# A change to a kernel

A Trainium2 kernel in Tile. Each change is traced through the code before it is run; then its result is given, and at the end why.

## The inputs

From the reference program:

~~~python
kernel_name = 'mk_adj_preln_d4_adj_128_52b722'
~~~

The reference program's inputs, by name, type and shape:

~~~text
x: float32 [3327, 128]
adj: float32 [3327, 3327]
L0_gnn_Wq: float32 [1024, 128]
L0_gnn_Wk: float32 [1024, 128]
L0_gnn_Wv: float32 [1024, 128]
L0_gnn_Wo: float32 [128, 1024]
L1_gnn_embed: float32 [128, 128]
L1_gnn_layer: float32 [256, 128]
L1_gnn_embed_bias: float32 [128]
L1_gnn_layer_bias: float32 [128]
L2_gnn_weight: float32 [128, 128]
L2_gnn_bias: float32 [128]
L3_gnn_W_in: float32 [128, 128]
L3_gnn_W_out: float32 [128, 128]
~~~

## The kernel

This version passes the check below. Parts that the changes do not touch are left out, as marked.

~~~python
from collections import deque
from contextlib import ExitStack
import concourse.bass as bass
import concourse.tile as tile
from concourse import mybir
from concourse._compat import with_exitstack
from concourse.bass import ds
from concourse.masks import make_identity
F32 = mybir.dt.float32
F32R = mybir.dt.float32r
I32 = mybir.dt.int32
AF = mybir.ActivationFunctionType
ALU = mybir.AluOpType
AX = mybir.AxisListType
PSUM = bass.MemoryType.PSUM
DRAM = bass.MemoryType.DRAM
P = 128
N = 3327
D = 128
H = 8
HD = D * H
NT = 26
NP = NT * P
NQ = NT // 2
HALF = NQ * P
KW = HALF // 4
HEADS = D
GN = HEADS * N
GP = GN + 4 * P
NC = 7
CW = 476
AW = 19 * NT
NG = HEADS // 4
HALF_SCALE = 0.5 * D ** -0.5
BOUND_MAX = 10.0
NOTHING = -1.0e30
LN_EPS = 1e-5
# ... lines 38 to 42 left out
def rows_of(t):
    return P - 1 if t == NT - 1 else P
def tiles_of(b):
    return range(4 * b, min(4 * b + 4, NT))
def pieces(m):
    return [(0, 112), (112, m)] if m == P - 1 else [(0, m)]
def width_of(c):
    return min(CW, N + 1 - c * CW)
def squares_of(c):
    return 0 if c < 0 else -(-min(CW * (c + 1), NP) // P)
@with_exitstack
def gnn_kernel(ctx: ExitStack, tc: tile.TileContext, x, adj, Wq, Wk, Wv, Wo, embed, layer,
               embed_bias, layer_bias, weight, bias, W_in, W_out, out):
    nc = tc.nc
    dram = ctx.enter_context(tc.tile_pool(name="dram", bufs=1, space=DRAM))
    const = ctx.enter_context(tc.tile_pool(name="const", bufs=1))
    ident = const.tile([P, P], F32, name="ident")
    make_identity(nc, ident)
    adjT = dram.tile([NP, NP], F32, name="adjT")
    by_key = adjT.rearrange("(r p q) n -> r q p n", r=2, q=NQ)
    v_d = dram.tile([NP, HD], F32, name="v_d")
    n2_d = {s: dram.tile([GP], F32, name=f"n2{s}_d") for s in "qk"}
    qS_d = dram.tile([2, H, GP], F32, name="qS_d")
    kS_d = dram.tile([2, H, GP], F32, name="kS_d")
    oT_d = dram.tile([H + 1, GP], F32, name="oT_d")
    rowmax_d = dram.tile([4, NP], F32, name="rowmax_d")
    bound_d = dram.tile([NP], F32, name="bound_d")
    shift_d = dram.tile([HEADS, NP], F32, name="shift_d")
    bmax = const.tile([P, NT], F32, name="bmax")
    def load_x(pool):
        xs = pool.tile([P, NT, D], F32, name="xs")
        nc.vector.memset(xs[96:P, NT - 1, :], 0.0)
        for p0, p1 in pieces(P - 1):
            nc.sync.dma_start(xs[p0:p1], x[p0 * NT:p1 * NT].rearrange("(p t) d -> p t d", t=NT))
        nc.sync.dma_start(xs[P - 1:P, 0:NT - 1, :],
                          x[(P - 1) * NT:N].rearrange("(p t) d -> p t d", p=1))
        return xs
    copies = [0]
    def evac(o, i, scale=None):
        copies[0] += 1
        if copies[0] % 2:
            if scale is None:
                nc.scalar.copy(o, i)
            else:
                nc.scalar.activation(o, i, AF.Copy, scale=scale)
        elif scale is None:
            nc.vector.tensor_copy(o, i)
        else:
            nc.vector.tensor_scalar(o, i, scale, None, op0=ALU.mult)
    def over_d(s):
        return s.unsqueeze(2).to_broadcast([P, NT, D])
    def over_t(v):
        return v.unsqueeze(1).to_broadcast([P, NT, D])
    class Small:
        def __init__(self, pool, pre):
            self.pool, self.pre, self.n = pool, pre, 0
        def new(self):
            self.n += 1
            return self.pool.tile([P, NT], F32, name=f"{self.pre}{self.n}")
        def tt(self, a, b, op):
            o = self.new()
            nc.vector.tensor_tensor(o, a, b, op=op)
            return o
        def mul(self, a, b):
            return self.tt(a, b, ALU.mult)
        def add(self, a, b):
            return self.tt(a, b, ALU.add)
        def ts(self, a, s1, op0, s2=None, op1=None):
            o = self.new()
            if op1 is None:
                nc.vector.tensor_scalar(o, a, s1, None, op0=op0)
            else:
                nc.vector.tensor_scalar(o, a, s1, s2, op0=op0, op1=op1)
            return o
        def recip(self, a):
            o = self.new()
            nc.vector.reciprocal(o, a)
            return o
        def div(self, a, b):
            return self.mul(a, self.recip(b))
        def act(self, a, f):
            o = self.new()
            nc.scalar.activation(o, a, f)
            return o
        def sqrt(self, a):
            v = self.ts(a, 1e-30, ALU.max)
            s = self.act(v, AF.Sqrt)
            return self.ts(self.add(s, self.div(v, s)), 0.5, ALU.mult)
        def artanh(self, a, top):
            v = self.ts(a, top, ALU.min)
            v2 = self.mul(v, v)
            s = self.ts(v2, 1.0 / 13.0, ALU.mult, 1.0 / 11.0, ALU.add)
            for k in (9.0, 7.0, 5.0, 3.0, 1.0):
                s = self.ts(self.mul(s, v2), 1.0 / k, ALU.add)
            s = self.mul(s, v)
            r = self.div(self.ts(v, 1.0, ALU.add), self.ts(v, -1.0, ALU.mult, 1.0, ALU.add))
            g = self.ts(self.act(r, AF.Ln), 0.5, ALU.mult)
            small = self.ts(v, 0.25, ALU.is_lt)
            return self.add(g, self.mul(small, self.tt(s, g, ALU.subtract)))
    def sumsq(sm, a, tmp):
        nc.scalar.activation(tmp, a, AF.Square)
        o = sm.new()
        nc.vector.tensor_reduce(o, tmp, axis=AX.X, op=ALU.add)
        return o
    def normed(sm, xs, h, tmp):
        s = sm.new()
        nc.vector.tensor_reduce(s, xs, axis=AX.X, op=ALU.add)
        mean = sm.ts(s, 1.0 / D, ALU.mult)
        nc.vector.tensor_tensor(h, xs, over_d(mean), op=ALU.subtract)
        var = sm.ts(sumsq(sm, h, tmp), 1.0 / D, ALU.mult, LN_EPS, ALU.add)
        r = sm.recip(sm.sqrt(var))
        nc.vector.tensor_tensor(h, h, over_d(r), op=ALU.mult)
        nc.vector.tensor_scalar(h, h, 0.0, None, op0=ALU.max)
    def transposed(psum, src, dst):
        for c in range(7):
            ps = psum.tile([P, 4, P], F32, name="ps_t")
            ts = tiles_of(c)
            for t in ts:
                nc.tensor.transpose(ps[:, t - 4 * c, :], src[:, t, :], ident)
            evac(dst[:, ts[0] * P:(ts[-1] + 1) * P],
                 ps[:, :len(ts), :].rearrange("p a b -> p (a b)"))
    def weight_T(pool, psum, w, name, order=None, scale=None):
        k = w.shape[0] // P
        raw = pool.tile([P, k, P], F32, name="w_raw", bufs=2)
        nc.sync.dma_start(raw, w.rearrange("(k p) d -> p k d", p=P))
        wt = pool.tile([P, k * P], F32, name=name)
        for k0 in range(0, k, 4):
            m = min(4, k - k0)
            ps = psum.tile([P, 4, P], F32, name="ps_t")
# ... lines 172 to 174 left out
            if order == "by element":
                i0, n = k0 * P // H, m * P // H
                evac(wt.rearrange("f (e i) -> f i e", e=H)[:, i0:i0 + n, :],
                     full.rearrange("f (i e) -> f i e", e=H), scale)
            else:
                evac(wt[:, k0 * P:(k0 + m) * P], full, scale)
        return wt
    def places(tensor, t0, nt, n_el, offset=0):
        return bass.AP(tensor=tensor.tensor, offset=tensor.offset + offset + t0 * P,
                       ap=[[NT * P, P], [GP, n_el], [1, nt * P]])
    class Square:
        def __init__(self, pool, s, r):
            self.pool, self.s, self.r = pool, s, r
        def load(self):
            s, r = self.s, self.r
            self.rows = self.pool.tile([P, 4, KW], F32, name="rows")
            whole = 4 if (s + 1) * P <= N else 3
            if whole < 4:
                nc.gpsimd.memset(self.rows[:, 3, :], 0.0)
            for i in range(4):
                w = KW - (r == 1 and i == 3)
                at = adj.offset + s * P * N + r * HALF + i * KW
                nc.sync.dma_start(self.rows[32 * i:32 * i + 32, 0:whole, :w], bass.AP(
                    tensor=adj.tensor, offset=at, ap=[[N, 32], [32 * N, whole], [1, w]]))
                if whole < 4:
                    m = N - s * P - 96
                    nc.sync.dma_start(self.rows[32 * i:32 * i + m, 3, :w], bass.AP(
                        tensor=adj.tensor, offset=at + 96 * N, ap=[[N, m], [1, w]]))
            if r:
                nc.gpsimd.memset(self.rows[96:P, :, KW - 1:KW], NOTHING)
            self.cols = self.pool.tile([P, NQ, P], F32, name="cols")
        def turn(self, j):
            nc.vector.transpose(self.cols[:, :, 32 * j:32 * j + 32],
                                self.rows[:, j, :].rearrange("p (x q) -> p q x", q=NQ))
        def store(self):
            nc.sync.dma_start(by_key[self.r].rearrange("q p n -> p q n")[:, :, self.s * P:(self.s + 1) * P],
                              self.cols)
        def largest(self, rm, j):
            nc.vector.tensor_reduce(rm[:, self.r, j:j + 1], self.rows[:, j, :], axis=AX.X, op=ALU.max)
    class Bound:
        def __init__(self, pool, s):
            self.pool, self.s = pool, s
            self.rm = pool.tile([P, 2, 4], F32, name=f"rm{s % 4}")
        def gather(self):
            nc.vector.tensor_tensor(self.rm[:, 0, :], self.rm[:, 0, :], self.rm[:, 1, :], op=ALU.max)
            for i in range(4):
                nc.sync.dma_start(rowmax_d[i, self.s * P:(self.s + 1) * P].rearrange("(j x) -> x j", x=32),
                                  self.rm[32 * i:32 * i + 32, 0, :])
        def back(self):
            self.four = self.pool.tile([P, 4], F32, name=f"four{self.s % 4}")
            nc.sync.dma_start(self.four, rowmax_d[:, self.s * P:(self.s + 1) * P].rearrange("i p -> p i"))
        def finish(self):
            b = self.pool.tile([P, 1], F32, name=f"b{self.s % 4}")
            nc.vector.tensor_reduce(b, self.four, axis=AX.X, op=ALU.max)
            nc.vector.tensor_tensor(b, b, bmax[:, self.s:self.s + 1], op=ALU.add)
            nc.sync.dma_start(bound_d[self.s * P:(self.s + 1) * P].unsqueeze(1), b)
    def squares(pool, s, small):
        b = Bound(small, s)
        for r in range(2):
            q = Square(pool, s, r)
            q.load()
            for j in range(4):
                q.turn(j)
            q.store()
            for j in range(4):
                q.largest(b.rm, j)
        return b
    def head_rows(tensor):
        return bass.AP(tensor=tensor.tensor, offset=tensor.offset, ap=[[N, HEADS], [1, N]])
    with tc.tile_pool(name="a1", bufs=1) as a1, tc.tile_pool(name="a2", bufs=2) as a2, \
            tc.tile_pool(name="a4", bufs=4) as a4, tc.tile_pool(name="a_t", bufs=1) as a_t, \
            tc.tile_pool(name="a_ps", bufs=6, space=PSUM) as a_ps, \
            tc.tile_pool(name="c_ps", bufs=1, space=PSUM) as c_ps:
# ... lines 248 to 250 left out
        h = a1.tile([P, NT, D], F32, name="h")
        tmp = a1.tile([P, NT, D], F32, name="tmp")
        hT = a1.tile([P, NP], F32, name="hT")
        normed(Small(a1, "s"), xs, h, tmp)
        transposed(a_ps, h, hT)
        ends = a1.tile([H + 1, P], F32, name="ends")
        nc.vector.memset(ends, 1.0)
        nc.vector.memset(ends[:H], 0.0)
        nc.gpsimd.dma_start(oT_d[:, GN:GN + P], ends)
        def projected(s, t, b):
            ps = a_ps.tile([P, 4 * P], F32, name="ps_t")
            nc.tensor.matmul(ps, hT[:, t * P:(t + 1) * P], w_t[s][:, b * 512:(b + 1) * 512], start=True, stop=True)
            return ps
        bounds = []
        for t0 in range(0, NT, 2):
            for s, to in (("q", qS_d), ("k", kS_d)):
                st = {i: a2.tile([P, H, 2 * P], F32R, name=f"st_{s}{i}") for i in range(2)}
                n2 = a2.tile([P, 2, P], F32, name=f"n2{s}")
                for i in range(2):
                    t = t0 + i
                    sq = a4.tile([P, H, P], F32, name="sq")
                    for b in range(2):
                        ps = projected(s, t, b)
                        by_e = ps.rearrange("p (e i) -> p e i", e=4)
                        part = (slice(None), slice(4 * b, 4 * b + 4), slice(i * P, (i + 1) * P))
                        nc.scalar.copy(st[0][part], by_e)
                        nc.vector.tensor_tensor(st[1][part], by_e, st[0][part].bitcast(F32), op=ALU.subtract)
                        nc.scalar.activation(sq[:, 4 * b:4 * b + 4, :], by_e, AF.Square)
                    for m in (4, 2, 1):
                        nc.gpsimd.tensor_tensor(n2[:, i:i + 1, :] if m == 1 else sq[:, 0:m, :],
                                                sq[:, 0:m, :], sq[:, m:2 * m, :], op=ALU.add)
                for half in range(2):
                    nc.sync.dma_start(places(to, t0, 2, H, half * H * GP), st[half].bitcast(F32))
                nc.gpsimd.dma_start(bass.AP(tensor=n2_d[s].tensor, offset=n2_d[s].offset + t0 * P,
                                            ap=[[NT * P, P], [1, 2 * P]]), n2.rearrange("p t i -> p (t i)"))
            if t0 % 6 == 0 and len(bounds) < squares_of(0):
                bounds.append(squares(a_t, len(bounds), a1))
                bounds[-1].gather()
        def bound_scores():
            kn = tmp.rearrange("p t d -> p (t d)")
            nc.sync.dma_start(kn[:, :N], head_rows(n2_d["k"]))
            km2 = a1.tile([P, 1], F32, name="km2")
            nc.vector.tensor_reduce(km2, kn[:, :N], axis=AX.X, op=ALU.max)
            qn = h.rearrange("p t d -> p (t d)")
            nc.gpsimd.memset(qn[:, N:NP], 0.0)
            nc.sync.dma_start(qn[:, :N], head_rows(n2_d["q"]))
            nc.vector.tensor_scalar(qn, qn, km2[:, 0:1], 1e-30, op0=ALU.mult, op1=ALU.max)
            b2 = a1.tile([P, NT], F32, name="b2")
            for b in range(7):
                ts = tiles_of(b)
                ps = a_ps.tile([P, 4, P], F32, name="ps_t")
                for t in ts:
                    nc.tensor.transpose(ps[:, t - 4 * b, :], qn[:, t * P:(t + 1) * P], ident)
                nc.vector.tensor_reduce(b2[:, ts[0]:ts[-1] + 1], ps[:, :len(ts), :], axis=AX.X, op=ALU.max)
            nc.scalar.activation(bmax, b2, AF.Sqrt)
            for b in bounds:
                b.back()
                b.finish()
            fm = a1.tile([P, 1], F32, name="fm")
            nc.vector.tensor_reduce(fm, bmax, axis=AX.X, op=ALU.max)
            ps = c_ps.tile([P, P], F32, name="ps_k")
            nc.tensor.transpose(ps[:1, :], fm, ident)
            fm1 = a1.tile([1, 1], F32, name="fm1")
            nc.vector.tensor_reduce(fm1, ps[:1, :], axis=AX.X, op=ALU.max)
            wide = const.tile([1, 1], I32, name="wide")
            nc.vector.tensor_scalar(wide, fm1, BOUND_MAX, None, op0=ALU.is_gt)
            return wide
        v_rows = v_d.rearrange("(p t) d -> p t d", t=NT)
        for t0 in range(0, NT, 2):
            if t0 == 12:
                wide = bound_scores()
            sv = a2.tile([P, 2, HD], F32, name="st_v")
            for i in range(2):
                for b in range(2):
                    evac(sv[:, i, b * 512:(b + 1) * 512], projected("v", t0 + i, b))
            nc.gpsimd.dma_start(v_rows[:, t0:t0 + 2], sv)
    oT_heads = oT_d[:, 0:GN].rearrange("e (d n) -> e d n", n=N)
    with tc.tile_pool(name="d1", bufs=1) as d1, tc.tile_pool(name="d2", bufs=2) as d2, \
            tc.tile_pool(name="d_ps", bufs=2, space=PSUM) as d_ps:
        loose = nc.values_load(wide[0:1, 0:1], min_val=0, max_val=1)
        def whole(src, w, name):
            o = d2.tile([H, 2, w], F32, name=name)
            nc.sync.dma_start(o, src.rearrange("i e n -> e i n"))
            nc.vector.tensor_tensor(o[:, 0], o[:, 0], o[:, 1], op=ALU.add)
            return o[:, 0]
        def part_of(tensor, d, c0, w, name):
            return whole(tensor[:, :, 0:GN].rearrange("i e (d n) -> i e d n", n=N)[
                :, :, ds(d, 1), c0:c0 + w].rearrange("i e a n -> i e (a n)"), w, name)
        with tc.If(loose > 0):
            for s in range(squares_of(0), NT):
                squares(d2, s, d2)
            for t in range(NT):
                m = rows_of(t)
                ar = d1.tile([P, N], F32, name="ar")
                nc.sync.dma_start(ar[:m], adj[t * P:t * P + m, :])
                with tc.For_i(0, HEADS, 1) as d:
                    kh = part_of(kS_d, d, 0, N, "kh")
                    qh = part_of(qS_d, d, t * P, m, "qh")
                    mx = d2.tile([P, 7], F32, name="mx")
                    for b in range(7):
                        w = min(512, N - 512 * b)
                        ps = d_ps.tile([P, 512], F32, name="ps_x")
                        nc.tensor.matmul(ps[:m, :w], qh, kh[:, 512 * b:512 * b + w], start=True, stop=True)
                        sc = d2.tile([P, 512], F32, name="sc")
                        nc.vector.tensor_tensor(sc[:m, :w], ps[:m, :w], ar[:m, 512 * b:512 * b + w], op=ALU.add)
                        nc.vector.tensor_reduce(mx[:m, b:b + 1], sc[:m, :w], axis=AX.X, op=ALU.max)
                    m1 = d2.tile([P, 1], F32, name="m1")
                    nc.vector.tensor_reduce(m1[:m], mx[:m], axis=AX.X, op=ALU.max)
                    nc.sync.dma_start(
                        shift_d[ds(d, 1), t * P:t * P + m].rearrange("a n -> (a n)").unsqueeze(1), m1[:m])
            for c in range(NC):
                c0 = c * CW
                w = min(CW, N - c0)
                ac = d1.tile([P, NT, CW], F32, name="ac")
                for t in range(NT):
                    nc.sync.dma_start(ac[:, t, :w], by_key[t // NQ, t % NQ, :, c0:c0 + w])
                with tc.For_i(0, HEADS, 1) as d:
                    kh = part_of(kS_d, d, 0, N, "kh")
                    qh = part_of(qS_d, d, c0, w, "qc")
                    mb = d2.tile([P, CW], F32, name="mb")
                    nc.sync.dma_start(mb[:, :w], shift_d[ds(d, 1), c0:c0 + w].to_broadcast([P, w]))
                    vh = d2.tile([P, NT, H], F32, name="vh")
                    for r in range(2):
                        nc.sync.dma_start(
                            vh[:, r * NQ:(r + 1) * NQ, :].rearrange("p t e -> p (t e)"), bass.AP(
                                tensor=v_d.tensor, offset=v_d.offset + r * HALF * H,
                                ap=[[N * H, HEADS], [NQ * H, P], [1, NQ * H]])[ds(d, 1)].rearrange("a p x -> (a p) x"))
                    va = d2.tile([P, NT, H + 1], F32, name="va")
                    nc.vector.memset(va, 1.0)
                    nc.vector.tensor_copy(va[:, :, 0:H], vh)
                    po = d_ps.tile([P, CW], F32, name="po_x")
                    for t in range(NT):
                        m = rows_of(t)
                        s = d_ps.tile([P, 4 * P], F32, name="ps_y")
                        k0 = t // NQ * HALF + t % NQ
                        nc.tensor.matmul(s[:m, :w], kh[:, k0:k0 + (m - 1) * NQ + 1:NQ], qh, start=True, stop=True)
                        ex = d2.tile([P, CW], F32, name="ex")
                        nc.vector.tensor_tensor(ex[:m, :w], s[:m, :w], ac[:m, t, :w], op=ALU.add)
                        nc.vector.tensor_tensor(ex[:m, :w], ex[:m, :w], mb[:m, :w], op=ALU.subtract)
                        nc.scalar.activation(ex[:m, :w], ex[:m, :w], AF.Exp, scale=2.0)
                        nc.tensor.matmul(po[:H + 1, :w], va[:m, t, :], ex[:m, :w],
                                         start=(t == 0), stop=(t == NT - 1))
                    oh = d2.tile([H + 1, CW], F32, name="oh")
                    nc.vector.tensor_copy(oh[:, :w], po[:H + 1, :w])
                    nc.sync.dma_start(oT_heads[:, ds(d, 1), c0:c0 + w].rearrange("e a n -> e (a n)"), oh[:, :w])
    with tc.tile_pool(name="e1", bufs=1) as e1, tc.tile_pool(name="e_adj", bufs=30) as e_adj, \
            tc.tile_pool(name="e2", bufs=2) as e2, tc.tile_pool(name="e_e", bufs=1) as e_e, \
            tc.tile_pool(name="e_t", bufs=1) as e_t, \
            tc.tile_pool(name="e_ps", bufs=1, space=PSUM) as e_ps:
        KT = [e1.tile([P, 3, HALF], F32R, name=f"KT{i}") for i in range(2)]
        QS = [e1.tile([P, 4, CW], F32R, name=f"QS{i}") for i in range(2)]
        VA = [e1.tile([P, NT, 4, H + 1], F32, name=f"VA{i}") for i in range(2)]
        seen = e1.tile([P, 3], F32, name="seen")
        S = [e_ps.tile([P, 3 if i == 0 else 2, 512], F32, name=f"S{i}") for i in range(3)]
        po = e_ps.tile([P, 512], F32, name="po")
        def load_qk(c, g):
            b = (c * NG + g) % 2
            w, c0 = width_of(c), c * CW
            for j in range(4):
                d = 4 * g + j
                k0, nk = max(0, j - 1), 1 if j in (0, 3) else 2
                q_d = qS_d[:, :, d * N + c0:d * N + c0 + w].rearrange("i e n -> (i e) n")
                for r in range(2):
                    r0 = 64 * r + 32 * (1 - j % 2)
                    k_d = kS_d[:, :, d * N + r * HALF:d * N + (r + 1) * HALF].rearrange("i e n -> (i e) n")
                    for i in range(2):
                        nc.sync.dma_start(KT[b][r0 + 16 * i:r0 + 16 * i + 16, k0:k0 + nk, :].bitcast(F32),
                                          k_d.unsqueeze(1).to_broadcast([16, nk, HALF]))
                    nc.sync.dma_start(QS[b][r0:r0 + 16, j, :w].bitcast(F32), q_d)
                    for i in range(2):
                        nc.sync.dma_start(QS[b][r0 + 16 + 8 * i:r0 + 24 + 8 * i, j, :w].bitcast(F32),
                                          q_d[8 - 8 * i:16 - 8 * i])
        def negate_q(c, g):
            b, w = (c * NG + g) % 2, width_of(c)
            for j in range(3):
                for r in range(2):
                    r0 = 64 * r + 32 * (1 - j % 2)
                    nc.gpsimd.tensor_scalar(QS[b][r0:r0 + 32, j + 1, :w], QS[b][r0:r0 + 32, j, :w].bitcast(F32),
                                            -1.0, 0.0, op0=ALU.mult, op1=ALU.add)
        def load_v(c, g):
            v = e2.tile([P, 4, NT * H], F32, name="VR", bufs=1)
            for r in range(2):
                nc.sync.dma_start(v[:, :, r * NQ * H:(r + 1) * NQ * H], bass.AP(
                    tensor=v_d.tensor, offset=v_d.offset + (4 * g * N + r * HALF) * H,
                    ap=[[NQ * H, P], [N * H, 4], [1, NQ * H]]))
            return v
        def spread_v(c, g, v):
            nc.gpsimd.tensor_copy(VA[(c * NG + g) % 2][:, :, :, 0:H], v.rearrange("p j (t e) -> p t j e", e=H))
        def all_here(c, g):
            return nc.gpsimd.tensor_copy(seen, KT[(c * NG + g) % 2][:, :, 0].bitcast(F32))
        def load_adj(c, t, shift):
            a = e_adj.tile([P, CW], F32, name="a")
            w = width_of(c)
            nc.sync.dma_start(a[:, :w], by_key[t % 2, t // 2, :, c * CW:c * CW + w])
            nc.gpsimd.tensor_tensor(a[:, :w], a[:, :w], shift[:, :w], op=ALU.subtract)
            return a
        def load_shift(c):
            s = e2.tile([P, CW], F32, name="shb", bufs=1)
            nc.sync.dma_start(s[:, :width_of(c)], bound_d[c * CW:c * CW + width_of(c)].unsqueeze(0)
                              .to_broadcast([P, width_of(c)]))
            return s
        with tc.If(loose < 1), tc.manual_schedule():
            for i in range(2):
                nc.gpsimd.memset(VA[i], 1.0)
            zero = e1.tile([32, 512], F32, name="zero")
            nc.vector.memset(zero, 0.0)
            for i in range(2):
                nc.vector.memset(QS[i][:, 0, :].bitcast(F32), 0.0)
            for bank in [s[:, i, :] for s in S for i in range(s.shape[1])] + [po]:
                nc.tensor.matmul(bank, zero[:, :P], zero, start=True, stop=True)
            pairs = [(c, g, q) for c in range(NC) for g in range(NG) for q in range(NQ)]
            n = len(pairs)
            adj_of, shift_of, v_of, e_of, here = {}, {}, {}, {}, {}
            def banks(u):
                return [2 * (u // 3 % 2), 1] if u % 3 == 0 else [0, 1]
            touched = [deque(maxlen=12) for i in range(3)]
            last = {}
            after = mybir.DependencyInfo(mybir.DependencyClass.Sync, mybir.DependencyReason.DATA)
            def touch(u, rows, x):
                of = {banks(u)[r] for r in rows}
                for y, other in touched[u % 3]:
                    if not of & other and x.ins.engine != y.ins.engine:
                        tc.declare_no_dep(x.ins, y.ins, reason="other banks")
                for i in of:
                    if (u % 3, i) in last:
                        tc.add_manual_dep(x.ins, last[u % 3, i].ins.name, after, reason="the same bank")
                    last[u % 3, i] = x
                touched[u % 3].append((x, of))
            def bank(u, r):
                return S[u % 3][:, banks(u)[r], :width_of(pairs[u][0])]
            def seed(u, r):
                c, g, q = pairs[u]
                w = width_of(c)
                touch(u, [r], nc.vector.tensor_copy(bank(u, r), adj_of[c][2 * q + r][:, :w]))
            def scores(u, j):
                c, g, q = pairs[u]
                w, b = width_of(c), (c * NG + g) % 2
                for r in range(2):
                    x = nc.tensor.matmul(
                        bank(u, r), KT[b][64 * r:64 * r + 64, max(0, j - 1), q::NQ],
                        QS[b][64 * r:64 * r + 64, j, :w], start=False, stop=True, skip_group_check=True)
                    if (j, q, r) == (0, 0, 0):
                        tc.add_manual_dep(x.ins, here.pop(c * NG + g).ins.name, after, reason="the loads")
                    touch(u, [r], x)
            def exps(u, j):
                w, lo = width_of(pairs[u][0]), min(banks(u))
                e = e_of[u, j] = e_e.tile([P, 2, CW], F32, name=f"e{j}", bufs=(5, 4, 3, 2)[j])
                for a, b in ((0, 2),) if j < 3 or u % 3 == 0 else ((0, 1), (1, 2)):
                    touch(u, range(a, b), nc.scalar.activation(e[:, a:b, :w], S[u % 3][:, lo + a:lo + b, :w],
                                                               AF.Exp, scale=2.0))
            def values(u, r):
                c, g, q = pairs[u]
                w, k = width_of(c), c * NG + g
                at = banks(u)[r] - min(banks(u))
                for j in range(4):
                    nc.tensor.matmul(po[32 * j:32 * j + H + 1, :w], VA[k % 2][:, r * NQ + q, j, :],
                                     e_of[u, j][:, at, :w], start=(q == 0 and r == 0),
                                     stop=(q == NQ - 1 and r == 1))
                if r == 0:
                    return
                for j in range(4):
                    del e_of[u, j]
            def store(u):
                c, g, q = pairs[u]
                w = width_of(c)
                o = e2.tile([P, CW], F32, name="OS")
                nc.vector.tensor_copy(o[:, :w], po[:, :w])
                w = min(w, N - c * CW)
                for j in range(4):
                    d = 4 * g + j
                    nc.gpsimd.dma_start(oT_d[:, d * N + c * CW:d * N + c * CW + w], o[32 * j:32 * j + H + 1, :w])
            def loads(u):
                c, g, q = pairs[u]
                k = c * NG + g
                if k + 1 < NC * NG:
                    nxt = divmod(k + 1, NG)
                    if q == 1:
                        load_qk(*nxt)
                        v_of[k + 1] = load_v(*nxt)
                    if q == 4:
                        negate_q(*nxt)
                        spread_v(*nxt, v_of.pop(k + 1))
                        here[k + 1] = all_here(*nxt)
                if c + 1 < NC and (g, q) == (0, 0):
                    plan_squares(c)
                if g == NG - 1 and c + 1 < NC:
                    if q == 0:
                        shift_of[c + 1] = load_shift(c + 1)
# ... lines 539 to 541 left out
            behind = {}
            def plan(u, f, *a):
                behind.setdefault(u, []).append((f, a))
            def plan_squares(c):
                for k, s in enumerate(range(squares_of(c), squares_of(c + 1))):
                    b = Bound(e_t, s)
                    for r in range(2):
                        sq, u = Square(e_t, s, r), (c * NG + 6 * k + 3 * r + 1) * NQ
                        plan(u, sq.load)
                        for j in range(4):
                            plan(u + 4 + j, sq.turn, j)
                            plan(u + 8 + j, sq.largest, b.rm, j)
                        plan(u + 8, sq.store)
                    plan(u + 12, b.gather)
                    plan(u + 16, b.back)
                    plan(u + 20, b.finish)
            v0 = load_v(0, 0)
            load_qk(0, 0)
            shift_of[0] = load_shift(0)
            negate_q(0, 0)
            spread_v(0, 0, v0)
            here[0] = all_here(0, 0)
            adj_of[0] = [load_adj(0, t, shift_of[0]) for t in range(NT)]
            def in_slot(i):
                j = -i % 4
                return (i - 3 * j) // 4, j
            for i in range(-4, 4 * n + 15):
                u, j = in_slot(i)
                if 0 <= u < n:
                    exps(u, j)
                u, at = (i + 4) // 4, i % 4
                if u < n and (u % 3 == 0 and at in (0, 2) or u % 3 and at == 1):
                    for r in range(2) if at == 1 else (at // 2,):
                        seed(u, r)
                u = (i - 14) // 4
                if at == 2 and 0 <= u < n and pairs[u][2] == NQ - 1:
                    store(u)
                if at == 3 and i > 0:
                    for f, a in behind.pop(i // 4, ()):
                        f(*a)
                if at % 2:
                    for k in (1, 2):
                        u, j = in_slot(i + k)
                        if 0 <= u < n:
                            scores(u, j)
                    u, r = ((i - 11) // 4, 0) if at == 3 else ((i - 13) // 4, 1)
                    if 0 <= u < n:
                        values(u, r)
# ... lines 590 to 592 left out
    with tc.tile_pool(name="f1", bufs=1) as f1, tc.tile_pool(name="f2", bufs=4) as f2, \
            tc.tile_pool(name="f_ps", bufs=3, space=PSUM) as f_ps:
        wo = f1.tile([P, HD], F32, name="wo")
        nc.sync.dma_start(wo, Wo)
        wo_e = wo.rearrange("o (i e) -> o e i", e=H)
        woT = f1.tile([P, H, P], F32, name="woT")
        for k0 in (0, 4):
            ps = f_ps.tile([P, 4, P], F32, name="ps_t")
            for i in range(4):
                nc.tensor.transpose(ps[:, i, :], wo_e[:, k0 + i, :], ident)
            evac(woT[:, k0:k0 + 4, :], ps)
        for t0 in range(0, NT, 2):
            ot = f2.tile([P, H + 1, 2 * P], F32, name="ot")
            (nc.sync if t0 % 4 else nc.gpsimd).dma_start(ot, places(oT_d, t0, 2, H + 1))
            rc = f2.tile([P, 2 * P], F32, name="rc")
            nc.vector.reciprocal(rc, ot[:, H, :])
            nc.vector.tensor_tensor(ot[:, 0:H, :], ot[:, 0:H, :], rc.unsqueeze(1).to_broadcast([P, H, 2 * P]),
                                    op=ALU.mult)
            for i in range(2):
                oT = f2.tile([P, H, P], F32, name="oT")
                for k0 in (0, 4):
                    ps = f_ps.tile([P, 4, P], F32, name="ps_t")
                    for e in range(4):
                        nc.tensor.transpose(ps[:, e, :], ot[:, k0 + e, i * P:(i + 1) * P], ident)
                    evac(oT[:, k0:k0 + 4, :], ps)
                py = f_ps.tile([P, D], F32, name="ps_y")
                for e in range(H):
                    nc.tensor.matmul(py, oT[:, e, :], woT[:, e, :], start=(e == 0), stop=(e == H - 1))
                nc.vector.tensor_tensor(xs[:, t0 + i, :], xs[:, t0 + i, :], py, op=ALU.add)
    big = ctx.enter_context(tc.tile_pool(name="big", bufs=1))
    wts = ctx.enter_context(tc.tile_pool(name="wts", bufs=1))
    strips = ctx.enter_context(tc.tile_pool(name="strips", bufs=4))
    ps_u = ctx.enter_context(tc.tile_pool(name="ps_u", bufs=1, space=PSUM))
    ps_s = ctx.enter_context(tc.tile_pool(name="ps_s", bufs=1, space=PSUM))
    emb_w = wts.tile([P, D], F32, name="emb_w")
    nc.sync.dma_start(emb_w, embed)
    lay_w = wts.tile([P, 2, D], F32, name="lay_w")
    nc.sync.dma_start(lay_w, layer.rearrange("(k p) d -> p k d", p=P))
    w_in = wts.tile([P, D], F32, name="w_in")
    nc.sync.dma_start(w_in, W_in)
    w_out = wts.tile([P, D], F32, name="w_out")
    nc.sync.dma_start(w_out, W_out)
    w2T = weight_T(wts, ps_s, weight, "w2T")
    def on_all(v, name):
        o = wts.tile([P, D], F32, name=name)
        nc.sync.dma_start(o, v.unsqueeze(0).to_broadcast([P, D]))
        return o
    eb = on_all(embed_bias, "eb")
    lb = on_all(layer_bias, "lb")
    hb = on_all(bias, "hb")
    def arr(name):
        return big.tile([P, NT, D], F32, name=name)
    def matT():
        return big.tile([P, NP], F32, name="hT"), big.tile([P, NP], F32, name="uT")
    def project(lhsT, w, dst):
        for c in range(7):
            ts = tiles_of(c)
            ps = ps_s.tile([P, 4, P], F32, name="ps_t")
            for t in ts:
                nc.tensor.matmul(ps[:, t - 4 * c, :], lhsT[:, t * P:(t + 1) * P], w, start=True, stop=True)
            evac(dst[:, ts[0]:ts[-1] + 1, :], ps[:, :len(ts), :])
    def aggregate(y, uT, strip_of, deg=None):
        width = [min(AW, N - c * AW) for c in range(7)]
        pu = [ps_u.tile([P, AW], F32, name=f"pu{c}") for c in range(7)]
        for t in range(NT):
            m = rows_of(t)
            s = strips.tile([P, N], F32, name="strip")
# ... lines 660 to 673 left out
    def strip_T(t, p0, p1):
        return adjT.rearrange("(p t) n -> t p n", t=NT)[t, p0:p1, 0:N]
    def strip_rows(t, p0, p1):
        return adj[p0 * NT + t:min(p1 * NT, N):NT, :]
    def to_rows(uT, dst):
        for c in range(7):
            ts = tiles_of(c)
            ps = ps_s.tile([P, 4, P], F32, name="ps_t")
            for t in ts:
                nc.tensor.transpose(ps[:, t - 4 * c, :], uT[:, t * P:(t + 1) * P], ident)
            evac(dst[:, ts[0]:ts[-1] + 1, :], ps[:, :len(ts), :])
    def scaled(dst, a, s):
        nc.vector.tensor_tensor(dst, a, over_d(s), op=ALU.mult)
    def row_sum(name, v, pool, tmp):
        o = pool.tile([P, 1], F32, name=name)
        nc.vector.tensor_tensor(tmp, v, v, op=ALU.mult)
        nc.vector.tensor_reduce(o, tmp, axis=AX.X, op=ALU.add)
        return o
# ... lines 692 to 703 left out
        be = sm.mul(sm.ts(x2, -1.0, ALU.mult, 1.0, ALU.add), rd)
        nc.vector.tensor_tensor(tmp, over_t(b), over_d(be), op=ALU.mult)
        scaled(dst, a, al)
        nc.vector.tensor_tensor(dst, dst, tmp, op=ALU.add)
    brow = wts.tile([P, D], F32, name="brow")
    with tc.tile_pool(name="g1", bufs=1) as g1:
# ... lines 710 to 748 left out
    with tc.tile_pool(name="h1", bufs=1) as h1:
        sm = Small(h1, "s")
        def clip_of(n):
            return sm.ts(sm.recip(n), L2_MAXNORM, ALU.mult, 1.0, ALU.min)
# ... lines 753 to 790 left out
    with tc.tile_pool(name="i1", bufs=1) as i1:
# ... lines 792 to 798 left out
        def over_degree(g):
            pos = sm.ts(g, 0.0, ALU.is_gt)
            return sm.recip(sm.add(sm.mul(g, pos), sm.ts(pos, -1.0, ALU.mult, 1.0, ALU.add)))
# ... lines 802 to 815 left out
_INS = ["x", "adj", "L0_gnn_Wq", "L0_gnn_Wk", "L0_gnn_Wv", "L0_gnn_Wo", "L1_gnn_embed", "L1_gnn_layer",
        "L1_gnn_embed_bias", "L1_gnn_layer_bias", "L2_gnn_weight", "L2_gnn_bias", "L3_gnn_W_in",
        "L3_gnn_W_out"]
_OUTS = [((N, D), "float32")]
def kernel(**inputs):
# ... lines 821 to 827 left out
    for name in _INS:
        a = _np.ascontiguousarray(inputs[name])
        arrays[f"in_{name}_dram"] = a
        args.append(nc.dram_tensor(f"in_{name}_dram", a.shape, _mybir.dt.from_np(a.dtype),
                                   kind="ExternalInput").ap())
    for i, (shape, dtype) in enumerate(_OUTS):
        dt = _mybir.dt.from_np(_np.dtype(dtype))
        args.append(nc.dram_tensor(f"out_{i}_dram", shape, dt, kind="ExternalOutput").ap())
# ... lines 836 to 840 left out
~~~

## The check

Each version is built for the chip and then run in the instruction-level simulator with its race detector on. The run must end, and the outputs must be finite and agree with the reference within bounds. A version can fail by a data race, a semaphore race, a deadlock, NaN or inf, wrong values, a read of memory that it has not written, or a refusal by the build. The simulator fills memory that was never written with NaN and refuses most reads of bytes that still belong to an earlier tile. Tile gives a tile its slot at its first write; tiles of one tag take their slots in the order in which the code first writes them, while other ready work may be reordered; a deadlock over slots is found when the kernel is built.

## Change 1, to the kernel above

~~~diff
--- before.py
+++ after.py
@@ -63,7 +63,7 @@
     v_d = dram.tile([NP, HD], F32, name="v_d")
     n2_d = {s: dram.tile([GP], F32, name=f"n2{s}_d") for s in "qk"}
     qS_d = dram.tile([2, H, GP], F32, name="qS_d")
-    kS_d = dram.tile([2, H, GP], F32, name="kS_d")
+    k_d = dram.tile([H, GP], F32, name="k_d")
     oT_d = dram.tile([H + 1, GP], F32, name="oT_d")
     rowmax_d = dram.tile([4, NP], F32, name="rowmax_d")
     bound_d = dram.tile([NP], F32, name="bound_d")
@@ -263,8 +263,9 @@
             return ps
         bounds = []
         for t0 in range(0, NT, 2):
-            for s, to in (("q", qS_d), ("k", kS_d)):
-                st = {i: a2.tile([P, H, 2 * P], F32R, name=f"st_{s}{i}") for i in range(2)}
+            for s in "qk":
+                st = {i: a2.tile([P, H, 2 * P], F32R if s == "q" else F32, name=f"st_{s}{i}")
+                      for i in range(2 if s == "q" else 1)}
                 n2 = a2.tile([P, 2, P], F32, name=f"n2{s}")
                 for i in range(2):
                     t = t0 + i
@@ -273,14 +274,19 @@
                         ps = projected(s, t, b)
                         by_e = ps.rearrange("p (e i) -> p e i", e=4)
                         part = (slice(None), slice(4 * b, 4 * b + 4), slice(i * P, (i + 1) * P))
-                        nc.scalar.copy(st[0][part], by_e)
-                        nc.vector.tensor_tensor(st[1][part], by_e, st[0][part].bitcast(F32), op=ALU.subtract)
+                        if s == "k":
+                            nc.vector.tensor_copy(st[0][part], by_e)
+                        else:
+                            nc.scalar.copy(st[0][part], by_e)
+                            nc.vector.tensor_tensor(st[1][part], by_e, st[0][part].bitcast(F32), op=ALU.subtract)
                         nc.scalar.activation(sq[:, 4 * b:4 * b + 4, :], by_e, AF.Square)
                     for m in (4, 2, 1):
                         nc.gpsimd.tensor_tensor(n2[:, i:i + 1, :] if m == 1 else sq[:, 0:m, :],
                                                 sq[:, 0:m, :], sq[:, m:2 * m, :], op=ALU.add)
-                for half in range(2):
-                    nc.sync.dma_start(places(to, t0, 2, H, half * H * GP), st[half].bitcast(F32))
+                if s == "k":
+                    nc.sync.dma_start(places(k_d, t0, 2, H), st[0])
+                for half in range(2) if s == "q" else ():
+                    nc.sync.dma_start(places(qS_d, t0, 2, H, half * H * GP), st[half].bitcast(F32))
                 nc.gpsimd.dma_start(bass.AP(tensor=n2_d[s].tensor, offset=n2_d[s].offset + t0 * P,
                                             ap=[[NT * P, P], [1, 2 * P]]), n2.rearrange("p t i -> p (t i)"))
             if t0 % 6 == 0 and len(bounds) < squares_of(0):
@@ -333,8 +339,13 @@
             nc.sync.dma_start(o, src.rearrange("i e n -> e i n"))
             nc.vector.tensor_tensor(o[:, 0], o[:, 0], o[:, 1], op=ALU.add)
             return o[:, 0]
-        def part_of(tensor, d, c0, w, name):
-            return whole(tensor[:, :, 0:GN].rearrange("i e (d n) -> i e d n", n=N)[
+        def k_of(d):
+            o = d2.tile([H, N], F32, name="kh")
+            nc.sync.dma_start(o, k_d[:, 0:GN].rearrange("e (d n) -> e d n", n=N)[:, ds(d, 1), :]
+                              .rearrange("e a n -> e (a n)"))
+            return o
+        def q_of(d, c0, w, name):
+            return whole(qS_d[:, :, 0:GN].rearrange("i e (d n) -> i e d n", n=N)[
                 :, :, ds(d, 1), c0:c0 + w].rearrange("i e a n -> i e (a n)"), w, name)
         with tc.If(loose > 0):
             for s in range(squares_of(0), NT):
@@ -344,8 +355,8 @@
                 ar = d1.tile([P, N], F32, name="ar")
                 nc.sync.dma_start(ar[:m], adj[t * P:t * P + m, :])
                 with tc.For_i(0, HEADS, 1) as d:
-                    kh = part_of(kS_d, d, 0, N, "kh")
-                    qh = part_of(qS_d, d, t * P, m, "qh")
+                    kh = k_of(d)
+                    qh = q_of(d, t * P, m, "qh")
                     mx = d2.tile([P, 7], F32, name="mx")
                     for b in range(7):
                         w = min(512, N - 512 * b)
@@ -365,8 +376,8 @@
                 for t in range(NT):
                     nc.sync.dma_start(ac[:, t, :w], by_key[t // NQ, t % NQ, :, c0:c0 + w])
                 with tc.For_i(0, HEADS, 1) as d:
-                    kh = part_of(kS_d, d, 0, N, "kh")
-                    qh = part_of(qS_d, d, c0, w, "qc")
+                    kh = k_of(d)
+                    qh = q_of(d, c0, w, "qc")
                     mb = d2.tile([P, CW], F32, name="mb")
                     nc.sync.dma_start(mb[:, :w], shift_d[ds(d, 1), c0:c0 + w].to_broadcast([P, w]))
                     vh = d2.tile([P, NT, H], F32, name="vh")
@@ -397,25 +408,38 @@
             tc.tile_pool(name="e2", bufs=2) as e2, tc.tile_pool(name="e_e", bufs=1) as e_e, \
             tc.tile_pool(name="e_t", bufs=1) as e_t, \
             tc.tile_pool(name="e_ps", bufs=1, space=PSUM) as e_ps:
-        KT = [e1.tile([P, 3, HALF], F32R, name=f"KT{i}") for i in range(2)]
+        KR = e1.tile([P, 3, HALF], F32, name="KR")
+        KT = e1.tile([P, NQ, 3, P], F32R, name="KT")
+        hi = [e1.tile([P, 3, P], F32R, name=f"hi{i}") for i in range(2)]
+        less = e1.tile([P, 1], F32, name="less")
         QS = [e1.tile([P, 4, CW], F32R, name=f"QS{i}") for i in range(2)]
         VA = [e1.tile([P, NT, 4, H + 1], F32, name=f"VA{i}") for i in range(2)]
-        seen = e1.tile([P, 3], F32, name="seen")
+        seen = e1.tile([P, 4], F32, name="seen")
         S = [e_ps.tile([P, 3 if i == 0 else 2, 512], F32, name=f"S{i}") for i in range(3)]
         po = e_ps.tile([P, 512], F32, name="po")
-        def load_qk(c, g):
+        def load_k(g):
+            for j in range(4):
+                d = 4 * g + j
+                k0, nk = max(0, j - 1), 1 if j in (0, 3) else 2
+                for r in range(2):
+                    of = k_d[:, d * N + r * HALF:d * N + (r + 1) * HALF]
+                    for i in range(4):
+                        r0 = 64 * r + 32 * (1 - j % 2) + 8 * i
+                        nc.sync.dma_start(KR[r0:r0 + 8, k0:k0 + nk, :],
+                                          of.unsqueeze(1).to_broadcast([8, nk, HALF]))
+        def sort_k(q, eng):
+            of = KR.rearrange("e k (p q) -> e q k p", q=NQ)[:, q]
+            h = hi[q % 2]
+            eng.tensor_copy(h, of)
+            eng.scalar_tensor_tensor(KT[:, q], h.bitcast(F32), less[:, 0:1], of, op0=ALU.mult, op1=ALU.add)
+        def load_q(c, g):
             b = (c * NG + g) % 2
             w, c0 = width_of(c), c * CW
             for j in range(4):
                 d = 4 * g + j
-                k0, nk = max(0, j - 1), 1 if j in (0, 3) else 2
                 q_d = qS_d[:, :, d * N + c0:d * N + c0 + w].rearrange("i e n -> (i e) n")
                 for r in range(2):
                     r0 = 64 * r + 32 * (1 - j % 2)
-                    k_d = kS_d[:, :, d * N + r * HALF:d * N + (r + 1) * HALF].rearrange("i e n -> (i e) n")
-                    for i in range(2):
-                        nc.sync.dma_start(KT[b][r0 + 16 * i:r0 + 16 * i + 16, k0:k0 + nk, :].bitcast(F32),
-                                          k_d.unsqueeze(1).to_broadcast([16, nk, HALF]))
                     nc.sync.dma_start(QS[b][r0:r0 + 16, j, :w].bitcast(F32), q_d)
                     for i in range(2):
                         nc.sync.dma_start(QS[b][r0 + 16 + 8 * i:r0 + 24 + 8 * i, j, :w].bitcast(F32),
@@ -437,7 +461,7 @@
         def spread_v(c, g, v):
             nc.gpsimd.tensor_copy(VA[(c * NG + g) % 2][:, :, :, 0:H], v.rearrange("p j (t e) -> p t j e", e=H))
         def all_here(c, g):
-            return nc.gpsimd.tensor_copy(seen, KT[(c * NG + g) % 2][:, :, 0].bitcast(F32))
+            return nc.gpsimd.tensor_copy(seen, QS[(c * NG + g) % 2][:, :, 0].bitcast(F32))
         def load_adj(c, t, shift):
             a = e_adj.tile([P, CW], F32, name="a")
             w = width_of(c)
@@ -456,6 +480,11 @@
             nc.vector.memset(zero, 0.0)
             for i in range(2):
                 nc.vector.memset(QS[i][:, 0, :].bitcast(F32), 0.0)
+            row = e1.tile([P, 1], I32, name="row")
+            nc.gpsimd.iota(row, pattern=[[0, 1]], base=0, channel_multiplier=1)
+            nc.vector.tensor_scalar(row, row, 8, None, op0=ALU.bitwise_and)
+            nc.vector.tensor_copy(less, row)
+            nc.vector.tensor_scalar(less, less, -0.125, None, op0=ALU.mult)
             for bank in [s[:, i, :] for s in S for i in range(s.shape[1])] + [po]:
                 nc.tensor.matmul(bank, zero[:, :P], zero, start=True, stop=True)
             pairs = [(c, g, q) for c in range(NC) for g in range(NG) for q in range(NQ)]
@@ -487,7 +516,7 @@
                 w, b = width_of(c), (c * NG + g) % 2
                 for r in range(2):
                     x = nc.tensor.matmul(
-                        bank(u, r), KT[b][64 * r:64 * r + 64, max(0, j - 1), q::NQ],
+                        bank(u, r), KT[64 * r:64 * r + 64, q, max(0, j - 1), :],
                         QS[b][64 * r:64 * r + 64, j, :w], start=False, stop=True, skip_group_check=True)
                     if (j, q, r) == (0, 0, 0):
                         tc.add_manual_dep(x.ins, here.pop(c * NG + g).ins.name, after, reason="the loads")
@@ -524,8 +553,13 @@
                 k = c * NG + g
                 if k + 1 < NC * NG:
                     nxt = divmod(k + 1, NG)
+                    if q == 3:
+                        load_k(nxt[1])
+                        for i in range(NQ):
+                            plan(u + (5 + i // 2 if i < 10 else i), sort_k, i,
+                                 nc.vector if g == NG - 1 else nc.gpsimd)
                     if q == 1:
-                        load_qk(*nxt)
+                        load_q(*nxt)
                         v_of[k + 1] = load_v(*nxt)
                     if q == 4:
                         negate_q(*nxt)
@@ -553,14 +587,17 @@
                             plan(u + 8 + j, sq.largest, b.rm, j)
                         plan(u + 8, sq.store)
                     plan(u + 12, b.gather)
-                    plan(u + 16, b.back)
-                    plan(u + 20, b.finish)
+                    plan(u + 18, b.back)
+                    plan(u + 29, b.finish)
             v0 = load_v(0, 0)
-            load_qk(0, 0)
+            load_k(0)
+            load_q(0, 0)
             shift_of[0] = load_shift(0)
             negate_q(0, 0)
             spread_v(0, 0, v0)
             here[0] = all_here(0, 0)
+            for q in range(NQ):
+                sort_k(q, nc.vector)
             adj_of[0] = [load_adj(0, t, shift_of[0]) for t in range(NT)]
             def in_slot(i):
                 j = -i % 4
~~~

### Trace

1. Hunks in order.
 - DRAM: `kS_d` [2,H,GP] becomes `k_d` [H,GP].
 - Projection: the k side stages one F32 tile by `nc.vector.tensor_copy` and stores it by `places(k_d, t0, 2, H)`.
 - Loose branch: `k_of` and `q_of` replace `part_of`.
 - e1: two `KT` become `KR`, one `KT` [P,13,3,128], `hi0`, `hi1`, `less`; `seen` grows to 4 columns.
 - `load_qk` splits into `load_k`, `sort_k`, `load_q`; `all_here` reads QS.
 - Set-up of `row` and `less`; `scores` indexes `KT[..., q, kk, :]`.
 - `loads` calls `load_k` at q=3 and plans 13 sorts; `back` moves to u+18 and `finish` to u+29; the prologue sorts on vector.

2. Who writes `k_d`? `places` gives `[[3328,128],[GP,8],[1,256]]`, and `st[0]` is [128,8,256], so the shapes match. Over t0 = 0..24 the store covers 128*3328 = 425984 elements a row. The largest read is head 127, r=1: 127*3327 + 3328 = 425857. `bound_scores` uses `n2_d`, whose writes still follow `sq`. No printed line still names `kS_d`; `load_qk`'s local `k_d` is gone with that function. The loose branch reads `k_d[:, 0:GN]` with `ds(d, 1)` in the shape `oT_heads` uses, and its matmul receives an [8, N] F32 tile. All that is read is written, under its name.

3. Are the rows of `KR` all written? `r0 = 64*r + 32*(1 - j%2) + 8*i`, i = 0..3, fills 32 rows. j=0: rows 32-63, plane 0. j=1: rows 0-31, planes 0,1. j=2: rows 32-63, planes 1,2. j=3: rows 0-31, plane 2. With r this is all 128 rows and 3 planes, 1664 columns each; nothing stays NaN.

4. Does the arithmetic rebuild the old layout? The old K block of 32 rows was (hi, lo, hi, lo) in eights. The Q block is (hi, lo), then `q_d[8:16]` = lo, then `q_d[0:8]` = hi. Now `row & 8` is 0 for rows 0-7 and 16-23 of a block and 8 for the others; times -0.125 gives 0 or -1. `(h * less) + of` is k rounded on writing F32R, i.e. hi, or k - h, i.e. lo. The four products hh, ll, hl, lh are kept. Column order: `"e k (p q) -> e q k p"` at q names key p*13+q, which `q::NQ` named before. Values agree.

5. Are the operands legal? `of`, `h` and `KT[:, q]` are each [128,3,128], all SBUF, all starting at partition 0, so the different-quadrant hazard of two-input VectorE instructions does not arise. `less` is an fp32 [P,1] scalar. GpSimd touches only SBUF here. The `bitwise_and` runs on int32 in and out; the Trainium skill says that raw-bit mode passes bits and takes a raw immediate. `tensor_copy` then converts 0 or 8 to fp32. An F32R output by gpsimd arithmetic already stands in `negate_q`. Whether `gpsimd.scalar_tensor_tensor` is accepted the Trainium skill does not say; that stays a small risk.

6. Can the single `KT` be overwritten too early? Take group k, base 13k. At u = 13k+3, sorts 0..9 go to slots 13k+8 .. 13k+12, two a slot, and 10, 11, 12 to 13k+13, 14, 15. They run at i = 4*slot+3. `in_slot` gives exp (u,j) at i = 4u+3j, and its scores are issued at most two steps before, so (u,3) by 4u+8.
 - Sort 0: i = 52k+35; old q=0 scores end by 52k+8.
 - Sort 9: i = 52k+51; old q=9 scores end by 52k+44.
 - Sort 12: i = 52k+63; old q=12 scores end by 52k+56.
 New scores for q=0 start near i = 52k+51, after sort 0; for q=10 near 52k+91, after sort 10 at 52k+55; for q=12 near 52k+99. Each read follows its write in code order, and Tile draws RAW and WAR edges across engines. The prologue runs all 13 sorts before the loop. The last group plans none, by `k + 1 < NC * NG`.

7. Can `KR` be reloaded before sort 12 reads it? Sort 12 stands in slot 13k+15 (i = 52k+63). The next `load_k` is in `loads(13k+16)`, q=3. The call of `loads` is among left-out lines. The printed q=1 `load_q` overwrites the QS buffer of group k-1, whose last scores fall by i = 4*(13k-1)+8 = 4*(13k+1); a call at or after 4u suits that. With the same timing `load_k` comes at i of at least 52k+64, one step after sort 12. The call itself cannot be read, so this closes by consistency only.

8. Is a load still awaited after `all_here` changes? `seen` [P,4] matches `QS[..][:, :, 0]`. Plane 0 rows 0-31 of each half are memset, and rows 32-63 are loaded; planes 1-3 are half loaded, half written by `negate_q`. `all_here` follows `negate_q` both in the prologue and at q=4. KT is now produced by an engine instruction, whose write Tile itself tracks against the matmul; the sort's copy tracks the 32 DMAs into KR.

9. Can gpsimd or vector wait in a circle? Sorts wait on earlier DMA loads and earlier scores; scores wait on earlier sorts and seeds. The sorts planned in g=31, where `load_adj` occupies gpsimd, go to vector, still in code order. `hi[q % 2]` shared by both engines carries tracked WAR edges. `here.pop(k)` finds its entry set at q=4 of the previous group. All edges point backwards.

10. Bound shifts: the largest k is 3, so r=1 gives u = (32c+22)*13, and `finish` at +29 lands in group 32c+24. `load_shift(c+1)` is at g=31. Tags `four0..3` and `b0..3` are reused only in the next c. Each `finish` still follows its `back`, 11 slots later; the order holds.

11. Space in the e phase, bytes per partition, each slot padded to 32: KR 19968 + KT 19968 + hi 3072 + QS 15232 + VA 7488 + zero 2048 + smalls about 100 = about 67880. e_adj 30*1920 = 57600; e2 3328+1920+3840 = 9088; e_e 14*3808 = 53312; e_t 6656*2 + about 384 = 13696. Sum about 201570; const ident, `bmax` and `wide` about 670 more, so about 202240. The limit is about 208 KiB, that is about 212,800. If `xs` (13312) were resident too, the sum would be about 215550, over; the old kernel would then have stood at about 212420, just fitting. The home of `xs` is in left-out lines. `load_x(pool)` takes its pool as a parameter, which suits a second load after this phase, yet that is not shown. The growth of about 3 KiB is safe in one reading and fatal in the other.

12. Weighing: values, rows, slot order and dependencies close on printed lines. The riskiest new access is the single-buffered `KT[:, q]`, closed by `plan(u + (5 + i // 2 if i < 10 else i), sort_k, i,` against the score times of step 6. What remains open is a build refusal, over SBUF space if `xs` is resident or over the gpsimd instruction, and less so the unseen `loads` call. The forecast is that the version passes.

Verdict before the run: it passes the check (chance of passing: 77 in 100).

### Result

The version was refused by the build.

~~~text
ValueError: I-5857: Engine Pool is invalid for TensorScalarPtr instruction. Must be DVE. A scalar_tensor_tensor runs only on the Vector engine (DVE), and the compiler refuses the program. Use nc.vector.scalar_tensor_tensor
  line 874, in kernel: gnn_kernel(tc, *args)
  line 618, in gnn_kernel: f(*a)
  line 434, in sort_k: eng.scalar_tensor_tensor(KT[:, q], h.bitcast(F32), less[:, 0:1], of, op0=ALU.mult, op1=ALU.add)
~~~

## Trying a fix

Step 5 left this open, as a small risk: the message's `TensorScalarPtr` is the `scalar_tensor_tensor` in `sort_k` (line 434), reached through `f(*a)` with `nc.gpsimd`. That instruction must run on DVE; the copy into `h` may stay on `eng`.

~~~diff
--- before.py
+++ after.py
@@ -432,5 +432,5 @@
             h = hi[q % 2]
             eng.tensor_copy(h, of)
-            eng.scalar_tensor_tensor(KT[:, q], h.bitcast(F32), less[:, 0:1], of, op0=ALU.mult, op1=ALU.add)
+            nc.vector.scalar_tensor_tensor(KT[:, q], h.bitcast(F32), less[:, 0:1], of, op0=ALU.mult, op1=ALU.add)
         def load_q(c, g):
             b = (c * NG + g) % 2
~~~

No printed `scalar_tensor_tensor` is left on Pool. Program order is unchanged: the VectorE instruction waits for the copy into `hi`, and the copy two sorts later waits for its read; both edges point backwards and are tracked. The operands stay in SBUF from partition 0, with no new space. Open risks are the space total of step 11, the rounding of the GpSimd copy to F32R, and the unseen call of `loads`. Passing is the likelier outcome. Chance of passing: 77 in 100.

The patched version was refused by the build.

~~~text
ValueError: Not enough space for pool "e_t" with 13.375 kb per partition, max_allocated=0 in MemoryType.SB. There was 10.71875 kb per partition left
  Pool allocated at kernel.py:409
  line 874, in kernel: gnn_kernel(tc, *args)
~~~

### A second try, on top of the first

The first fault is gone: the build passes the Pool instruction and stops at SBUF space, which it had hidden. Pool `e_t` asks for 13.375 kb per partition, that is 2 * 6656 bytes for `rows` and `cols` plus 384 for small tiles, and 10.71875 kb are left, so 2720 bytes are missing. Step 11 left this total open. The change exchanged two `KT` of 19968 bytes for `KR` and one `KT` of the same size, which gained nothing, and added `hi0` and `hi1`, 3072 bytes, in `e1`. A repair has to free 2720. `sort_k` can round into `KT[:, q]` and finish there in place, so both `hi` tiles can go. Cutting `e_adj` would depend on left-out lines 539 to 541.

~~~diff
--- before.py
+++ after.py
@@ -411,5 +411,4 @@
         KR = e1.tile([P, 3, HALF], F32, name="KR")
         KT = e1.tile([P, NQ, 3, P], F32R, name="KT")
-        hi = [e1.tile([P, 3, P], F32R, name=f"hi{i}") for i in range(2)]
         less = e1.tile([P, 1], F32, name="less")
         QS = [e1.tile([P, 4, CW], F32R, name=f"QS{i}") for i in range(2)]
@@ -430,7 +429,6 @@
         def sort_k(q, eng):
             of = KR.rearrange("e k (p q) -> e q k p", q=NQ)[:, q]
-            h = hi[q % 2]
-            eng.tensor_copy(h, of)
-            nc.vector.scalar_tensor_tensor(KT[:, q], h.bitcast(F32), less[:, 0:1], of, op0=ALU.mult, op1=ALU.add)
+            eng.tensor_copy(KT[:, q], of)
+            nc.vector.scalar_tensor_tensor(KT[:, q], KT[:, q].bitcast(F32), less[:, 0:1], of, op0=ALU.mult, op1=ALU.add)
         def load_q(c, g):
             b = (c * NG + g) % 2
~~~

Freeing 3072 bytes leaves 13.71875 kb for the 13.375 kb of `e_t`, 352 bytes to spare. The second instruction reads and writes the same elements in the same order, as `normed` does with `h`. The copy now also waits for the old scores on column block q, which by step 6 stand earlier in the code. Open risks are the F32R rounding of the GpSimd copy and the unseen call of `loads`; passing is likelier. Chance of passing: 77 in 100.

The patched version passed the check.

The patched version passed, not run on a chip. The patch cures both faults: the arithmetic of `sort_k` runs on VectorE, and without `hi` pool `e_t` fits. It gives up GpSimd for that instruction in the planned sorts, where `eng` now chooses only the copy, and a copy that need not wait for the old scores on `KT[:, q]`. The in-place form was run only together with the move to VectorE.

## Why change 1 failed

An engine passed as an argument has to accept every instruction that the helper issues on it; the builder's message says that `scalar_tensor_tensor` runs only on VectorE, and the planned sorts of every group but `g == NG - 1` issued it on GpSimd. Before the change no printed line issued it on any engine.

The second rule is that pools open together share one partition budget, and a pool that no longer fits in what is left is refused, here `e_t`, the last SBUF pool of the phase. Two `KT` without `hi` tiles had kept `e_t` inside it.

On a chip. The build refuses this version, so no program exists and nothing reaches a chip.

The trace in hindsight. Step 5 underrated the fault: it "stays a small risk". The `negate_q` line that it cites for the F32R output is a `gpsimd.tensor_scalar` with immediates, a different instruction, so it does not answer the question of the opcode. Before the change the printed lines use gpsimd for `tensor_tensor`, `tensor_scalar`, `tensor_copy`, `memset` and DMAs. An opcode new to Pool, reached on the first group, was an open legality question. That GpSimd touches only SBUF there is true but does not decide which opcodes it accepts.

Step 11 set out two totals and chose neither. The second run bears out the larger reading: without `xs` its sum leaves room, while the build came up short. That `xs` is what stays resident is likely, but rests on left-out lines. By the same reading the old kernel just fitted, so an added 3 KiB deserved more weight.

Step 12 named both refusals, then forecast a pass at 77 in 100. Its "riskiest new access", the single `KT`, held in the patched version, as step 6 had argued. Its words that slot order closes on printed lines go beyond step 7, which closed the reload of `KR` by consistency only.

To carry over. When a helper takes its engine as an argument, check each instruction that it issues on that argument against every engine that is passed. An opcode that no printed line issues on that engine is an open question until a rule or a passing use of the same opcode closes it. When a space total fits in one reading only, count what the change adds against the worse reading.
